# A change to a kernel

A Trainium2 kernel in Tile for eight cores. Each change is traced through the code before it is run; then its result is given, and at the end why.

## The inputs

From the reference program:

~~~python
kernel_name = 'mk_prb_d1_jaxref_r8_c470a9'
~~~

The reference program's inputs, by name, type and shape, before any split over the cores:

~~~text
L0_attn_x: bfloat16 [16, 512, 128]
L0_attn_Wq: bfloat16 [128, 1024]
L0_attn_Wk: bfloat16 [128, 1024]
L0_attn_Wv: bfloat16 [128, 1024]
L0_attn_Wo: bfloat16 [1024, 128]
L0_attn_bo: bfloat16 [128]
L0_attn_rel_pos_bias: bfloat16 [16, 128]
L0_ffn_wqkv: bfloat16 [2, 128, 1536]
L0_ffn_q_scale: bfloat16 [2, 64]
L0_ffn_k_scale: bfloat16 [2, 64]
L0_ffn_wo: bfloat16 [2, 512, 128]
L0_ffn_ln_g: bfloat16 [2, 128]
L0_ffn_ln_b: bfloat16 [2, 128]
L0_ffn_w1: bfloat16 [2, 128, 682]
L0_ffn_b1: bfloat16 [2, 682]
L0_ffn_w2: bfloat16 [2, 341, 128]
L0_ffn_b2: bfloat16 [2, 128]
~~~

## The kernel

This version passes the check below.

~~~python
import numpy as np
import ml_dtypes
from concourse import mybir
import concourse.bass as bass
from concourse.libnrt import PhysicalAddress, get_dma_mask_from_physical, logical_to_physical_core_id
A = mybir.AluOpType
AF = mybir.ActivationFunctionType
BF = mybir.dt.bfloat16
F32 = mybir.dt.float32
NEG = -1e30
RLO, RHI = 1e-30, 1e20
def input_shard_spec():
    return {"L0_attn_x": (("core_a", "core_b", "hbm"), None, None)}
def _consts():
    c = {}
    c["ident"] = np.eye(128)
    c["flip"] = np.eye(128)[::-1]
    c["center"] = np.eye(128) - 1.0 / 128
    c["mean"] = np.full((128, 128), 1.0 / 128)
    r = np.arange(128)[:, None] - 64
    q = np.arange(64)[None, :]
    ok = (r <= q) & (q <= r + 64)
    m = np.where(ok, 0.0, NEG)
    m0 = np.where(ok & (r >= 0), 0.0, NEG)
    c["mask"] = np.concatenate([m0] + [m] * 7, axis=1)
    sel = np.zeros((128, 4, 128))
    for j in range(4):
        for p in range(128):
            for o in range(128):
                if o // 8 == j * 4 + p // 32:
                    sel[p, j, o] = 1.0
    c["sel"] = sel.reshape(128, 512)
    n, dh = 512, 64
    half_idx = np.arange(0, dh, 2, dtype=np.float32)
    inv_freq = (1.0 / 10000.0 ** (half_idx / dh)).astype(np.float32)
    t = np.arange(n, dtype=np.float32)
    fr = t[:, None] * inv_freq[None, :]
    base = (half_idx + 0.4 * dh) / (1.4 * dh)
    power = (t - n // 2) / 32.0
    sc = base[None, :] ** power[:, None]
    cos, sin = np.cos(fr), np.sin(fr)
    for nm, a in (("cq", cos * sc), ("sq", sin * sc), ("ck", cos / sc), ("sk", sin / sc)):
        c[nm] = np.tile(a.T, (4, 1))
    offs, parts, o = {}, [], 0
    for k, v in c.items():
        offs[k] = (o, v.shape[1])
        parts.append(v)
        o += v.shape[1]
    return offs, np.concatenate(parts, axis=1).astype(ml_dtypes.bfloat16)
def _maskq():
    qq = np.arange(64)[:, None]
    r = np.arange(128)[None, :] - 64
    ok = (r <= qq) & (qq <= r + 64)
    m = np.where(ok, 0.0, NEG)
    m0 = np.where(ok & (r >= 0), 0.0, NEG)
    top = np.concatenate([m0, m, m, m], axis=1)
    bot = np.concatenate([m, m, m, m], axis=1)
    return np.concatenate([top, bot], axis=0).astype(ml_dtypes.bfloat16)
def kernel(tc, ins, outs):
    nc = tc.nc
    out = outs[0]
    x = ins["L0_attn_x"]
    offs, cnp = _consts()
    cdram = nc.inline_tensor(cnp, name="kconst")
    mqdram = nc.inline_tensor(_maskq(), name="kmaskq")
    NC = cnp.shape[1]
    SMALL = offs["cq"][0]
    from contextlib import ExitStack
    with ExitStack() as es:
        cp = es.enter_context(tc.sbuf_pool(name="const", bufs=1))
        wp = es.enter_context(tc.sbuf_pool(name="work", bufs=2))
        pA = es.enter_context(tc.psum_pool(name="psA", bufs=4))
        pF = es.enter_context(tc.psum_pool(name="psF", bufs=2))
        cur = [0]
        def atile(shape=(128, 512), dt=F32):
            return pA.tile([*shape], dt, name="a", tag="a")
        def ftile(shape=(128, 512), dt=F32):
            return pF.tile([*shape], dt, name=f"f{cur[0]}", tag=f"f{cur[0]}")
        def nosync(frm, to):
            tc.add_manual_dep(frm, to.name, mybir.DependencyInfo(mybir.DependencyClass.NoSync, mybir.DependencyReason.DATA), reason="table order")
        def act(*a, **k):
            i = nc.scalar.activation(*a, **k)
            ins = getattr(i, "ins", i)
            return ins
        pes = ExitStack()
        pp = pes.enter_context(tc.sbuf_pool(name="pro", bufs=1))
        nc.scalar.preload_act_table_set("natural_log_exp_and_others")
        xt = pp.tile([128, 8, 128], BF, name="xt")
        nc.sync.dma_start(out=xt[:].rearrange("p (b m) c -> p b m c", b=2), in_=x[:, :, :].rearrange("b (p m) c -> p b m c", m=4))
        cs = cp.tile([128, SMALL], BF, name="cs")
        ct = pp.tile([128, NC - SMALL], BF, name="ct")
        nc.scalar.dma_start(out=cs[:, :SMALL], in_=cdram[:, :SMALL])
        def C(k):
            o, n = offs[k]
            return cs[:, o:o + n] if o < SMALL else ct[:, o - SMALL:o - SMALL + n]
        zt = cp.tile([128, 128], BF, name="zt")
        nc.vector.memset(zt[:], 0.0)
        wup = atile()
        for _ in range(9):
            nc.tensor.matmul(wup[:].rearrange("p (k f) -> p k f", k=4), zt[:], zt[:].unsqueeze(1).to_broadcast([128, 4, 128]), start=True, stop=True)
        wraw = []
        wvf = []
        for l in range(2):
            wraw.append(pp.tile([128, 1024], BF, name=f"wraw{l}"))
            wvf.append(cp.tile([128, 512], BF, name=f"wvf{l}"))
        wq = cp.tile([128, 1024], BF, name="wq")
        wk = cp.tile([128, 1024], BF, name="wk")
        wv = cp.tile([128, 1024], BF, name="wv")
        nc.sync.dma_start(out=wraw[0][:], in_=ins["L0_ffn_wqkv"][0, :, 0:1024])
        nc.scalar.dma_start(out=wv[:], in_=ins["L0_attn_Wv"][:, :])
        nc.sync.dma_start(out=wvf[0][:], in_=ins["L0_ffn_wqkv"][0, :, 1024:1536])
        nc.scalar.dma_start(out=wq[:], in_=ins["L0_attn_Wq"][:, :])
        nc.sync.dma_start(out=wk[:], in_=ins["L0_attn_Wk"][:, :])
        nc.sync.dma_start(out=ct[:], in_=cdram[:, SMALL:])
        rows = pp.tile([32, 128], BF, name="rows")
        nc.vector.memset(rows[:], 0.0)
        relb = cp.tile([16, 128], BF, name="relb")
        for ti, nm in enumerate(("L0_ffn_q_scale", "L0_ffn_k_scale")):
            src = ins[nm][:, :].rearrange("l (f d) -> (l f) d", f=2).unsqueeze(1).to_broadcast([4, 4, 32])
            nc.sync.dma_start(out=rows[ti * 4:ti * 4 + 4, :].rearrange("r (h d) -> r h d", h=4), in_=src)
        nc.sync.dma_start(out=rows[8:10, :], in_=ins["L0_ffn_ln_g"][:, :])
        nc.sync.dma_start(out=rows[10:12, :], in_=ins["L0_ffn_ln_b"][:, :])
        nc.sync.dma_start(out=rows[12:14, :], in_=ins["L0_ffn_b2"][:, :])
        b1v = ins["L0_ffn_b1"][:, :].rearrange("l (a j) -> (l a) j", a=2)
        for k, n in enumerate((128, 128, 85)):
            nc.sync.dma_start(out=rows[14 + k * 4:18 + k * 4, 0:n], in_=b1v[:, k * 128:k * 128 + n])
        nc.sync.dma_start(out=relb[:], in_=ins["L0_attn_rel_pos_bias"][:, :])
        nc.sync.dma_start(out=wraw[1][:], in_=ins["L0_ffn_wqkv"][1, :, 0:1024])
        nc.sync.dma_start(out=wvf[1][:], in_=ins["L0_ffn_wqkv"][1, :, 1024:1536])
        w1a = pp.tile([128, 2, 682], BF, name="w1a")
        nc.sync.dma_start(out=w1a[:], in_=ins["L0_ffn_w1"][:, :, :].rearrange("l p c -> p l c"))
        w1s = [w1a[:, 0], w1a[:, 1]]
        wo2, w2s = [], []
        for l in range(2):
            t = cp.tile([128, 4, 128], BF, name=f"wo2{l}")
            nc.sync.dma_start(out=t[:], in_=ins["L0_ffn_wo"][l, :, :].rearrange("(k p) c -> p k c", p=128))
            wo2.append(t)
            t = cp.tile([128, 3, 128], BF, name=f"w2{l}")
            nc.sync.dma_start(out=t[:, 0:2, :], in_=ins["L0_ffn_w2"][l, 0:256, :].rearrange("(k p) c -> p k c", p=128))
            nc.sync.dma_start(out=t[:85, 2, :], in_=ins["L0_ffn_w2"][l, 256:341, :])
            w2s.append(t)
        wo = cp.tile([128, 8, 128], BF, name="wo")
        nc.sync.dma_start(out=wo[:], in_=ins["L0_attn_Wo"][:, :].rearrange("(k p) c -> p k c", p=128))
        bob = cp.tile([128, 2, 128], BF, name="bob")
        nc.sync.dma_start(out=bob[:, 0, :], in_=ins["L0_attn_bo"][:].partition_broadcast(128))
        nc.sync.dma_start(out=bob[:, 1, :], in_=ins["L0_ffn_b2"][1, :].partition_broadcast(128))
        GW = [512, 512]
        gath = [nc.dram_tensor(f"gath{b}", [8, 128, GW[b]], BF) for b in range(2)]
        xcopy = nc.dram_tensor("xcopy", [128, 1024], BF)
        gx = nc.dram_tensor("gx", [8, 128, 1024], BF)
        def zero_gath(b, after):
            flat = gath[b][:, :, :].flatten()
            i = nc.sync.dma_start(out=flat[0:524288].rearrange("(q k f) -> q k f", q=128, f=128), in_=zt[:].unsqueeze(1).to_broadcast([128, 32, 128]))
            nosync(getattr(i, "ins", i), getattr(after, "ins", after))
        ident = C("ident")
        eps5 = cp.tile([128, 1], F32, name="eps5")
        nc.vector.memset(eps5[:], 1e-5)
        eps30 = cp.tile([128, 1], F32, name="eps30")
        nc.vector.memset(eps30[:], 1e-30)
        st = cp.tile([128, 8, 6], F32, name="st")
        mv = cp.tile([128, 8, 2], F32, name="mv")
        lv = cp.tile([128, 8], F32, name="lv")
        rs = cp.tile([128, 8], F32, name="rs")
        xn = pp.tile([128, 8, 128], BF, name="xn")
        xnT = cp.tile([128, 1024], BF, name="xnT")
        hT0 = cp.tile([128, 2, 512], BF, name="hT")
        nc.gpsimd.memset(hT0[64:128, :, 0:1], 0.0)
        def input_norm(b):
            ts = range(b * 4, b * 4 + 4)
            for t in ts:
                nc.vector.bn_stats(out=st[:, t, :], in_=xt[:, t, :])
            for t in ts:
                nc.vector.bn_aggr(out=mv[:, t, :], in_=st[:, t, :])
            act(lv[:, b * 4:b * 4 + 4], mv[:, b * 4:b * 4 + 4, 1], AF.Ln, bias=eps5[:, 0:1])
            act(rs[:, b * 4:b * 4 + 4], lv[:, b * 4:b * 4 + 4], AF.Exp, scale=-0.5)
            for t in ts:
                nc.vector.tensor_scalar(out=xn[:, t, :], in0=xt[:, t, :], scalar1=mv[:, t, 0:1], scalar2=rs[:, t:t + 1],
                                        op0=A.subtract, op1=A.mult)
            xnp = ftile([128, 512], BF)
            for t in ts:
                nc.tensor.transpose(xnp[:, (t - b * 4) * 128:(t - b * 4 + 1) * 128], xn[:, t, :], ident)
            nc.vector.tensor_copy(xnT[:, b * 512:(b + 1) * 512].rearrange("c (p m) -> c p m", m=4), xnp[:].rearrange("c (m p) -> c p m", m=4))
            shift_into(hT0, xnT, b, nc.vector)
        def shift_into(dst, src, b, eng):
            eng.tensor_copy(dst[0:64, b, :], src[0:64, b * 512:(b + 1) * 512])
            eng.tensor_copy(dst[64:128, b, 1:512], src[64:128, b * 512:b * 512 + 511])
        HB = [(0, 128), (128, 128), (256, 85)]
        wqk = []
        tabs = []
        w1p = []
        b1p = []
        for l in range(2):
            wqk.append(cp.tile([128, 2, 2, 2, 128], BF, name=f"wqk{l}"))
            tabs.append(cp.tile([128, 2, 2, 2, 512], BF, name=f"tab{l}"))
        def permute_qk(l):
            for ty in range(2):
                for g in range(2):
                    nc.gpsimd.tensor_copy(
                        wqk[l][:, ty, g].rearrange("p f (h d) -> p f h d", h=4),
                        wraw[l][:, ty * 512 + g * 256:ty * 512 + g * 256 + 256].rearrange("p (h f d) -> p f h d", h=4, f=2))
        def tables(l, eng):
            tt = tabs[l]
            for ty, (cn, sn) in enumerate((("cq", "sq"), ("ck", "sk"))):
                ia, ib = ty * 4 + l * 2, ty * 4 + l * 2 + 1
                for k, nm, v, c in ((0, cn, cv, ia), (0, cn, cv, ib), (1, sn, ncv, ib), (1, sn, cv, ia)):
                    half = 1 if (k == 0) == (c == ib) else 0
                    eng.tensor_scalar(out=tt[:, ty, k, half, :], in0=C(nm), scalar1=v[:, c:c + 1], scalar2=None, op0=A.mult)
        permute_qk(0)
        input_norm(0)
        input_norm(1)
        KP = [cp.tile([128, 2, 2, 576], BF, name=f"KP{b}") for b in range(2)]
        QP = [cp.tile([128, 2, 2, 512], BF, name=f"QP{b}") for b in range(2)]
        VO = [cp.tile([128, 4, 8, 65], BF, name=f"VO{b}") for b in range(2)]
        VE = [cp.tile([128, 4, 8, 65], BF, name=f"VE{b}") for b in range(2)]
        VA = cp.tile([128, 8, 16, 65], BF, name="VA")
        for b in range(2):
            nc.gpsimd.memset(KP[b][:, :, :, 0:64], 0.0)
            nc.gpsimd.memset(VO[b][:, :, :, 64:65], 1.0)
            nc.gpsimd.memset(VE[b][0:64, 0, :, :], 0.0)
        nc.gpsimd.memset(VA[:, :, :, 64:65], 1.0)
        gT2 = cp.tile([128, 3, 2, 512], BF, name="gT")
        rcs = cp.tile([128, 64, 4], F32, name="rcs")
        guard = [False]
        def normalize(o, dst, k):
            rc = rcs[:, k, :].unsqueeze(2)
            nc.vector.reciprocal(rc, o[:, :, 64:65])
            nc.vector.tensor_tensor(out=dst, in0=o[:, :, 0:64], in1=rc.to_broadcast([128, 4, 64]), op=A.mult)
        rnd = {}
        def ffn_qkv(l, b):
            h = hT0[:, b, :]
            XS = {}
            SQS = {}
            for ty in range(2):
                for g in range(2):
                    X = wp.tile([128, 2, 512], BF, name="X", bufs=8)
                    SQ = wp.tile([128, 2, 512], BF, name="SQ", bufs=3)
                    XS[ty, g] = X
                    SQS[ty, g] = SQ
                    for f in range(2):
                        p = ftile()
                        nc.tensor.matmul(p[:], wqk[l][:, ty, g, f, :], h, start=True, stop=True)
                        if f and l == 0 and b == 0:
                            nc.vector.tensor_copy(X[:, f, :], p[:])
                        else:
                            act(X[:, f, :], p[:], AF.Copy)
                    nc.vector.tensor_tensor(out=SQ[:], in0=X[:], in1=X[:], op=A.mult)
                    yield
            pn = ftile()[:]
            i = 0
            for ty in range(2):
                for g in range(2):
                    for f in range(2):
                        nc.tensor.matmul(pn, C("sel")[:, (ty * 2 + g) * 128:(ty * 2 + g + 1) * 128], SQS[ty, g][:, f, :],
                                         start=(i == 0), stop=(i == 7))
                        i += 1
            yield
            act(pn, pn, AF.Ln, bias=eps30[:, 0:1])
            rn = wp.tile([128, 512], BF, name="rn", bufs=2)
            act(rn[:], pn, AF.Exp, scale=-0.5)
            nc.vector.tensor_scalar(out=rn[:], in0=rn[:], scalar1=1e12, scalar2=None, op0=A.min)
            RN = wp.tile([128, 4, 512], BF, name="RN", bufs=1)
            for j in range(4):
                rnd[l, b] = nc.sync.dma_start(out=RN[:, j, :], in_=rn[j * 32:j * 32 + 32:8, :].unsqueeze(1).to_broadcast([4, 32, 512]))
            for m in range(4):
                p = ftile()
                nc.tensor.matmul(p[:], h[:, m * 128:(m + 1) * 128], wvf[l][:], start=True, stop=True)
                act(VO[b][:, m, :, 0:64], p[:].rearrange("p (h d) -> p h d", h=8), AF.Copy)
                yield
            nc.sync.dma_start(out=VE[b][64:128, :], in_=VO[b][0:64, :])
            nc.sync.dma_start(out=VE[b][0:64, 1:4], in_=VO[b][64:128, 0:3])
            for g in range(2):
                for ty in range(2):
                    Xv = XS[ty, g][:]
                    XH = XS[ty, g]
                    eng = nc.gpsimd if g else nc.vector
                    nc.vector.tensor_tensor(out=XH[:], in0=Xv, in1=RN[:, ty * 2 + g:ty * 2 + g + 1, :].to_broadcast([128, 2, 512]), op=A.mult)
                    m1 = wp.tile([128, 2, 512], BF, name="m1", bufs=1)
                    m2 = wp.tile([128, 2, 512], BF, name=f"m2{g}", bufs=1)
                    nc.vector.tensor_tensor(out=m1[:], in0=XH[:], in1=tabs[l][:, ty, 0], op=A.mult)
                    eng.tensor_tensor(out=m2[:], in0=XH[:, ::-1, :], in1=tabs[l][:, ty, 1], op=A.mult)
                    dst = QP[b][:, g] if ty == 0 else KP[b][:, g, :, 64:576]
                    nc.vector.tensor_tensor(out=dst, in0=m1[:], in1=m2[:], op=A.add)
        def ffn_attn(l, b):
            O = wp.tile([128, 4, 512], BF, name="Of", bufs=2)
            Pj = {}
            def sim(g, hp):
                S = [ftile(), ftile()]
                for h in range(2):
                    nc.tensor.matmul(S[h][:], ident, C("mask"), start=True, stop=False)
                for w in range(8):
                    for f in range(2):
                        for hh in range(2):
                            h = hp * 2 + hh
                            nc.tensor.matmul(S[hh][:, w * 64:w * 64 + 64],
                                             KP[b][32 * h:32 * h + 32, g, f, w * 64:w * 64 + 128],
                                             QP[b][32 * h:32 * h + 32, g, f, w * 64:w * 64 + 64],
                                             start=False, stop=(f == 1 and w == 7), tile_position=(32 * h, 0))
                for hh in range(2):
                    P = wp.tile([128, 512], BF, name=f"Pf{b}", bufs=2)
                    act(P[:], S[hh][:], AF.Exp, scale=8.0)
                    Pj[g, hp, hh] = P
            def sim_max(g, hp):
                for hh in range(2):
                    h = hp * 2 + hh
                    S = ftile([128, 4, 128])
                    nc.tensor.matmul(S[:], ident, maskq, start=True, stop=False)
                    for w in range(8):
                        for f in range(2):
                            nc.tensor.matmul(S[(w % 2) * 64:(w % 2) * 64 + 64, w // 2, :],
                                             QP[b][32 * h:32 * h + 32, g, f, w * 64:w * 64 + 64],
                                             KP[b][32 * h:32 * h + 32, g, f, w * 64:w * 64 + 128],
                                             start=False, stop=(f == 1 and w >= 6), tile_position=(32 * h, (w % 2) * 64))
                    mx = wp.tile([128, 4, 1], F32, name="mx", bufs=2)
                    nc.vector.tensor_reduce(out=mx[:, :, 0], in_=S[:], op=A.max, axis=mybir.AxisListType.X)
                    nc.vector.tensor_tensor(out=S[:], in0=S[:], in1=mx[:].to_broadcast([128, 4, 128]), op=A.subtract)
                    E = wp.tile([128, 2, 512], BF, name="SQ", bufs=3)
                    act(E[:, 0, :], S[:].rearrange("p m k -> p (m k)"), AF.Exp, scale=8.0)
                    tp = ftile([128, 512], BF)
                    for m in range(4):
                        nc.tensor.transpose(tp[:, m * 128:(m + 1) * 128], E[:, 0, m * 128:(m + 1) * 128], ident)
                    P = wp.tile([128, 512], BF, name=f"Pf{b}", bufs=2)
                    nc.vector.tensor_copy(P[:], tp[:])
                    Pj[g, hp, hh] = P
            def pv(g, hp):
                for hh in range(2):
                    P = Pj.pop((g, hp, hh))
                    o_ = ftile()
                    nc.tensor.matmul(o_[:], ident, C("mask"), start=True, stop=True)
                    o = o_[:, 0:260].rearrange("p (m d) -> p m d", m=4)
                    hd = g * 4 + hp * 2 + hh
                    for w in range(8):
                        V = VE[b] if w % 2 == 0 else VO[b]
                        nc.tensor.matmul(o[(w % 2) * 64:(w % 2) * 64 + 64, w // 2, :], P[:, w * 64:w * 64 + 64],
                                         V[:, w // 2, hd, :], start=True, stop=True)
                    normalize(o, O[:, :, hd * 64:hd * 64 + 64], 32 + l * 16 + b * 8 + hd)
            js = [(g, hp) for g in range(2) for hp in range(2)]
            for j in js:
                (sim_max if guard[0] else sim)(*j)
                yield
                pv(*j)
                yield
            yield from ffn_o(l, b, O)
        def ffn_o(l, b, O):
            OT = O
            tps = [ftile([128, 2, 512], BF), ftile([128, 2, 512], BF)]
            for k in range(4):
                for m in range(4):
                    nc.tensor.transpose(tps[k // 2][:, k % 2, m * 128:(m + 1) * 128], O[:, m, k * 128:(k + 1) * 128], ident)
            nc.vector.tensor_copy(OT[:, 0:2, :], tps[0][:])
            act(OT[:, 2:4, :], tps[1][:], AF.Copy)
            yield
            y = ftile()[:]
            for k in range(4):
                nc.tensor.matmul(y, wo2[l][:, k, :], OT[:, k, :], start=(k == 0), stop=(k == 3))
            res = xnT if l == 0 else x2T[0]
            nc.vector.tensor_tensor(out=x1[:, b * 512:(b + 1) * 512], in0=y, in1=res[:, b * 512:(b + 1) * 512], op=A.add)
            shift_into(h20, x1, b, nc.vector)
            yield
        h20 = cp.tile([128, 2, 512], BF, name="h2")
        nc.gpsimd.memset(h20[64:128, :, 0:1], 0.0)
        hns = cp.tile([128, 2, 512], BF, name="hns")
        def ffn_ln(l, b):
            hc, va = ftile()[:], ftile()[:]
            nc.tensor.matmul(hc, C("center"), h20[:, b, :], start=True, stop=True)
            sq = wp.tile([128, 512], BF, name="lsq", bufs=1)
            act(sq[:], hc, AF.Square)
            nc.tensor.matmul(va, C("mean"), sq[:], start=True, stop=True)
            act(va, va, AF.Ln, bias=eps5[:, 0:1])
            rstd = wp.tile([128, 512], BF, name="rstd", bufs=1)
            act(rstd[:], va, AF.Exp, scale=-0.5)
            nc.vector.tensor_tensor(out=hns[:, b, :], in0=hc, in1=rstd[:], op=A.mult)
            yield
        def ffn_mlp(l, b):
            gp = None
            for k, (o, n) in enumerate(HB):
                pg = ftile()
                nc.tensor.matmul(pg[:n, :], w1p[l][:, 341 + o:341 + o + n], hns[:, b, :], start=True, stop=True)
                gi = act(gT2[:n, k, b, :], pg[:n, :], AF.Gelu, bias=b1p[l][:n, 3 + k:4 + k])
                if gp is not None:
                    nosync(gi, gp)
                gp = gi
            t = nc.scalar.preload_act_table_set("natural_log_exp_and_others")
            t = getattr(t, "ins", t)
            nosync(t, gi)
            yield
            for k, (o, n) in enumerate(HB):
                pa = ftile()
                nc.tensor.matmul(pa[:n, :], w1p[l][:, o:o + n], hns[:, b, :], start=True, stop=True)
                nc.vector.scalar_tensor_tensor(out=gT2[:n, k, b, :], in0=pa[:n, :], scalar=b1p[l][:n, k:k + 1], in1=gT2[:n, k, b, :],
                                               op0=A.add, op1=A.mult)
            yield
            if l == 0:
                y = ftile()[:]
                for k, (o, n) in enumerate(HB):
                    nc.tensor.matmul(y, w2s[l][:n, k, :], gT2[:n, k, b, :], start=(k == 0), stop=(k == 2))
                nc.vector.scalar_tensor_tensor(out=x2T[0][:, b * 512:(b + 1) * 512], in0=y, scalar=b2f[:, l:l + 1],
                                               in1=x1[:, b * 512:(b + 1) * 512], op0=A.add, op1=A.add)
                shift_into(hT0, x2T[0], b, nc.vector)
                yield
        def attn_v(t):
            for hf in range(2):
                p = atile()
                nc.tensor.matmul(p[:], xnT[:, t * 128:(t + 1) * 128], wv[:, hf * 512:(hf + 1) * 512], start=True, stop=True)
                act(VA[:, t, hf * 8:hf * 8 + 8, 0:64], p[:].rearrange("p (h d) -> p h d", h=8), AF.Copy)
        Ps = {}
        QKs = {}
        def attn_qk(b, pr):
            QK = wp.tile([128, 2, 512], BF, name="QK", bufs=2)
            QKs[b, pr] = QK
            for i, w in enumerate((wq, wk)):
                p = atile()
                nc.tensor.matmul(p[:], w[:, pr * 128:(pr + 1) * 128], xnT[:, b * 512:(b + 1) * 512], start=True, stop=True)
                if i:
                    act(QK[:, i, :], p[:], AF.Copy)
                else:
                    nc.vector.tensor_copy(QK[:, i, :], p[:])
        SEGS = [[(0, 512, 0)], [(1, 384, 0), (3, 128, 384)], [(2, 256, 0)]]
        def attn_s(b, pr, i):
            QK = QKs[b, pr]
            if i == 0:
                Ps[b, pr] = wp.tile([128, 2, 3, 512], BF, name="Pa", bufs=3)
            P = Ps[b, pr]
            S = [atile(), atile()]
            tot = 0
            for kb, n, o in SEGS[i]:
                tot += n
                for h in range(2):
                    nc.tensor.matmul(S[h][:, o:o + n], QK[64 * h:64 * h + 64, 1, kb * 128:(kb + 1) * 128],
                                     QK[64 * h:64 * h + 64, 0, kb * 128:kb * 128 + n], start=True, stop=False)
                for h in range(2):
                    nb = min(n, 256)
                    nc.tensor.matmul(S[h][:, o:o + nb], C("flip"), EB[:, pr * 2 + h, 0:nb], start=False, stop=True)
            for h in range(2):
                act(P[:, h, i, 0:tot], S[h][:, 0:tot], AF.Exp, scale=1.0 / 64)
        def attn_s_max(b, pr):
            QK = QKs[b, pr]
            P = Ps[b, pr] = wp.tile([128, 2, 3, 512], BF, name="Pa", bufs=3)
            B = wp.tile([128, 2, 512], BF, name="X", bufs=8)
            nc.sync.dma_start(out=B[:], in_=bass.AP(tensor=bscr, offset=pr * 2 * 640, ap=[[1, 128], [640, 2], [1, 512]]))
            for h in range(2):
                for qt in range(4):
                    n = (qt + 1) * 128
                    S = atile()
                    nc.tensor.matmul(S[:, 0:n], QK[64 * h:64 * h + 64, 0, qt * 128:n], QK[64 * h:64 * h + 64, 1, 0:n], start=True, stop=False)
                    nc.tensor.matmul(S[:, 0:n], C("flip"), B[:, h, 512 - n:512], start=False, stop=True)
                    mx = wp.tile([128, 4, 1], F32, name="mx", bufs=2)
                    nc.vector.tensor_reduce(out=mx[:, 0:1, 0], in_=S[:, 0:n], op=A.max, axis=mybir.AxisListType.X)
                    nc.vector.tensor_scalar(out=mx[:, 1, :], in0=mx[:, 0, :], scalar1=-1.0 / 64, scalar2=None, op0=A.mult)
                    E = wp.tile([128, 2, 512], BF, name="SQ", bufs=3)
                    act(E[:, 0, 0:n], S[:, 0:n], AF.Exp, scale=1.0 / 64, bias=mx[:, 1, :])
                    tp = atile([128, 512], BF)
                    for kb in range(qt + 1):
                        nc.tensor.transpose(tp[:, kb * 128:(kb + 1) * 128], E[:, 0, kb * 128:(kb + 1) * 128], ident)
                    for kb in range(qt + 1):
                        dst = P[:, h, kb, (qt - kb) * 128:(qt - kb + 1) * 128] if kb < 3 else P[:, h, 1, 384:512]
                        nc.vector.tensor_copy(dst, tp[:, kb * 128:(kb + 1) * 128])
        OAs = {}
        def attn_pv(b, pr, h):
            P = Ps[b, pr]
            if h == 0:
                OAs[b, pr] = wp.tile([128, 4, 128], BF, name="OA", bufs=2)
            else:
                Ps.pop((b, pr))
            OA = OAs[b, pr]
            o = atile([128, 4, 65])
            hd = pr * 2 + h
            for qt in range(4):
                for kb in range(qt + 1):
                    if kb < 3:
                        lt = P[:, h, kb, (qt - kb) * 128:(qt - kb + 1) * 128]
                    else:
                        lt = P[:, h, 1, 384:512]
                    nc.tensor.matmul(o[:, qt, :], lt, VA[:, b * 4 + kb, hd, :], start=(kb == 0), stop=(kb == qt))
            normalize(o, OA[:, :, h * 64:h * 64 + 64], b * 16 + hd)
        def attn_tp(b, pr):
            OA = OAs.pop((b, pr))
            tp = atile([128, 512], BF)
            for m in range(4):
                nc.tensor.transpose(tp[:, m * 128:(m + 1) * 128], OA[:, m, :], ident)
            nc.vector.tensor_copy(OT0[:, pr, :], tp[:])
        ot = [cp.tile([128, GW[b]], BF, name=f"outt{b}") for b in range(2)]
        def attn_out(b):
            y = atile([128, 4, 128])
            for m in range(4):
                for k in range(8):
                    nc.tensor.matmul(y[:, m, :], OT0[:, k, m::4], wo[:, k, :], start=(k == 0), stop=(k == 7))
            nc.vector.tensor_tensor(out=xb[:, b * 4:b * 4 + 4, :], in0=y[:], in1=xb[:, b * 4:b * 4 + 4, :], op=A.add)
        def final(b):
            y = ftile([128, 4, 128])
            for m in range(4):
                ops = [(gT2[:n, k, b, m::4], w2s[1][:n, k, :]) for k, (o, n) in enumerate(HB)]
                ops += [(x1[:, b * 512 + m:(b + 1) * 512:4], ident)]
                for i, (l_, r_) in enumerate(ops):
                    nc.tensor.matmul(y[:, m, :], l_, r_, start=(i == 0), stop=(i == len(ops) - 1))
            nc.vector.tensor_tensor(out=ot[b][:, 0:512].rearrange("p (m c) -> p m c", m=4), in0=y[:], in1=xb[:, b * 4:b * 4 + 4, :], op=A.add)
        cnt = cp.tile([128, 4], F32, name="cnt")
        cntb = cp.tile([128, 2], BF, name="cntb")
        def in_range(v, lo, hi, acc):
            g = wp.tile([128, 256], BF, name="rng", bufs=1)
            n, p = v.shape[1], v.shape[0]
            nc.vector.tensor_scalar(out=g[0:p, 0:n], in0=v, scalar1=lo, scalar2=None, op0=A.is_ge)
            nc.vector.scalar_tensor_tensor(out=g[0:p, 0:n], in0=v, scalar=hi, in1=g[0:p, 0:n], op0=A.is_le, op1=A.mult)
            nc.vector.tensor_reduce(out=acc, in_=g[0:p, 0:n], op=A.add, axis=mybir.AxisListType.X)
        I32 = mybir.dt.int32
        myfl = cp.tile([1, 1], I32, name="myfl")
        fl = cp.tile([1, 8], I32, name="fl")
        nc.vector.memset(fl[:], 0)
        def check_sums():
            in_range(rcs[:].rearrange("p k m -> p (k m)"), RLO, RHI, cnt[:, 0:1])
            nc.vector.tensor_tensor(out=cntb[:, 0:1], in0=cnt[:, 0:1], in1=cnt[:, 1:2], op=A.add)
            bad = ftile([128, 4])
            nc.tensor.matmul(bad[:, 0:1], C("mean"), cntb[:, 0:1], start=True, stop=True)
            nc.vector.tensor_scalar(out=myfl[:], in0=bad[0:1, 0:1], scalar1=272.0, scalar2=-128.0, op0=A.subtract, op1=A.mult)
        pairs = [(b, pr) for b in range(2) for pr in range(8)]
        outdone = [False, False]
        def attn_units():
            attn_qk(*pairs[0])
            yield
            for t in range(4):
                attn_v(t)
                yield
            for i in range(16 + 2):
                prev = pairs[i - 2] if i >= 2 else None
                if i + 1 < 16:
                    attn_qk(*pairs[i + 1])
                    yield
                if i < 16:
                    attn_s(*pairs[i], 0)
                    yield
                if prev:
                    attn_pv(*prev, 0)
                    yield
                if i < 16:
                    attn_s(*pairs[i], 1)
                    yield
                if prev:
                    attn_pv(*prev, 1)
                    yield
                if i < 16:
                    attn_s(*pairs[i], 2)
                    yield
                if prev:
                    b, pr = prev
                    attn_tp(b, pr)
                    yield
                    if pr == 7:
                        attn_out(b)
                        outdone[b] = True
                        yield
                if 2 <= i < 6:
                    attn_v(4 + i - 2)
                    yield
        def ffn_units(b):
            for l in range(2):
                yield from ffn_qkv(l, b)
                yield from ffn_attn(l, b)
                yield from ffn_ln(l, b)
                yield from ffn_mlp(l, b)
        outv = out[:, :, :].rearrange("(r b) (p m) c -> b r p (m c)", b=2, m=4)
        def gather(cc, b):
            for arm in tc.SwitchCoreId([mybir.EngineType.Pool], n=512):
                node = arm.node_id_4
                phys = [logical_to_physical_core_id(arm.logical - arm.logical % 8 + r, node, trn_type="TRN2") for r in range(8)]
                rank = arm.logical % 8
                to = PhysicalAddress.from_phys(phys[0], node_id=node)
                if b:
                    cc.remote_dma(fl[0:1, rank:rank + 1], myfl[:], remote_sem=cc.sems[2], pid=to.pnc, routing_id=to.rid,
                                  dma_engine_mask=get_dma_mask_from_physical(phys[rank], phys[0]))
                cc.remote_dma(gath[b][rank, :, :], ot[b][:], remote_sem=cc.sems[b], pid=to.pnc, routing_id=to.rid,
                              dma_engine_mask=get_dma_mask_from_physical(phys[rank], phys[0]))
                if b == 0:
                    cc.remote_dma(gx[rank, :, :], xcopy[:, :], remote_sem=cc.sems[b], pid=to.pnc, routing_id=to.rid,
                                  dma_engine_mask=get_dma_mask_from_physical(phys[rank], phys[0]))
                if rank == 0:
                    tot = (2 - b) * sum(bin(get_dma_mask_from_physical(p, phys[0])).count("1") for p in phys)
                    if b:
                        cc.wait_inc(cc.sems[2], tot, acquire=[fl[:]])
                    cc.wait_inc(cc.sems[b], tot, acquire=[gath[b][:, :, :]] + ([] if b else [gx[:, :, :]]))
        def store(b):
            i = nc.sync.dma_start(out=outv[b], in_=gath[b][:, :, 0:512])
            after = rnd[1, 1]
            nosync(getattr(i, "ins", i), getattr(after, "ins", after))
        au, f0, f1 = attn_units(), ffn_units(0), ffn_units(1)
        def steps(g, n=1):
            cur[0] = 1 if g is f1 else 0
            for _ in range(n):
                if next(g, "end") == "end":
                    return False
            return True
        steps(f0, 4)
        cvp = atile([128, 32], BF)
        nc.tensor.transpose(cvp[:], rows[:], ident[0:32, 0:32])
        cv = cp.tile([128, 32], F32, name="cv")
        nc.vector.tensor_copy(cv[:], cvp[:])
        ncv = cp.tile([128, 8], F32, name="ncv")
        nc.vector.tensor_scalar(out=ncv[:], in0=cv[:, 0:8], scalar1=-1.0, scalar2=None, op0=A.mult)
        lnbb = cp.tile([128, 2], BF, name="lnbb")
        nc.vector.tensor_copy(lnbb[:], cv[:, 10:12])
        lngf = cv[:, 8:10]
        b2f = cv[:, 12:14]
        tables(0, nc.vector)
        permute_qk(1)
        tables(1, nc.gpsimd)
        for l in range(2):
            bp = atile([128, 6])
            nc.vector.memset(bp[:], 0.0)
            for ag in range(2):
                for k, (o, n) in enumerate(HB):
                    nc.tensor.matmul(bp[:n, ag * 3 + k:ag * 3 + k + 1], w1s[l][:, ag * 341 + o:ag * 341 + o + n],
                                     lnbb[:, l:l + 1], start=True, stop=True)
            bb = cp.tile([128, 6], F32, name=f"b1p{l}")
            nc.vector.tensor_tensor(out=bb[:].rearrange("p (a k) -> p a k", a=2), in0=bp[:].rearrange("p (a k) -> p a k", a=2), in1=cv[:, 14:26].rearrange("p (k l a) -> p l a k", k=3, l=2)[:, l], op=A.add)
            b1p.append(bb)
            t = cp.tile([128, 682], BF, name=f"w1p{l}")
            nc.vector.tensor_scalar(out=t[:], in0=w1s[l], scalar1=lngf[:, l:l + 1], scalar2=None, op0=A.mult)
            w1p.append(t)
        xb = cp.tile([128, 8, 128], F32, name="xb")
        nc.gpsimd.tensor_tensor(out=bob[:, 0, :], in0=bob[:, 0, :], in1=bob[:, 1, :], op=A.add)
        nc.gpsimd.tensor_tensor(out=xb[:], in0=xt[:], in1=bob[:, 0:1, :].to_broadcast([128, 8, 128]), op=A.add)
        nb0 = cp.tile([16, 1], F32, name="nb0")
        nc.vector.tensor_scalar(out=nb0[:], in0=relb[:, 0:1], scalar1=-1.0, scalar2=None, op0=A.mult)
        erow = cp.tile([16, 384], BF, name="erow")
        nc.vector.memset(erow[:, 0:127], NEG)
        nc.vector.memset(erow[:, 255:384], 0.0)
        nc.vector.tensor_scalar(out=erow[:, 127:255], in0=relb[:, ::-1], scalar1=nb0[:, 0:1], scalar2=None, op0=A.add)
        erow_d = erow[:, 127:255]
        escr = nc.dram_tensor("escr", [16, 384], BF)
        nc.sync.dma_start(out=escr[:, :], in_=erow[:])
        EB = cp.tile([128, 16, 256], BF, name="EB")
        hank = bass.AP(tensor=escr, offset=0, ap=[[1, 128], [384, 16], [1, 256]])
        nc.sync.dma_start(out=EB[:], in_=hank)
        pes.close()
        cp2 = es.enter_context(tc.sbuf_pool(name="const2", bufs=1, reuse_waits="tile"))
        x1 = cp2.tile([128, 1024], BF, name="x1T")
        x1T = [x1, x1]
        x2T = [cp2.tile([128, 1024], BF, name="x2T")]
        OT0 = cp2.tile([128, 8, 512], BF, name="OTA")
        OTA = [OT0, OT0]
        nc.vector.memset(cnt[:], 0.0)
        in_range(erow_d, -64.0, 64.0, cnt[0:16, 1:2])
        order = [f0] * 5
        order += [f0, f1] * 60
        nf, na = 125, 120
        fi, ai = 4, 0
        alive = {0: True, 1: True}
        for g in order + [f0, f1] * 20:
            which = 0 if g is f0 else 1
            if alive[which]:
                alive[which] = steps(g)
                fi += alive[which]
            while ai * nf < (fi - 10) * na and steps(au):
                ai += 1
        while not outdone[0]:
            steps(au)
        zero_gath(0, rnd[0, 1])
        zero_gath(1, rnd[0, 1])
        i = nc.sync.dma_start(out=xcopy[:, :], in_=x[:, :, :].flatten().rearrange("(p f) -> p f", p=128))
        nosync(getattr(i, "ins", i), rnd[0, 1].ins)
        cur[0] = 0
        final(0)
        with tc.collective(replica_groups=[list(range(8))], shared_outs=[g_[:, :, :] for g_ in gath + [gx]] + [fl[:]], sems=3) as cc:
            cc.wait_entry_barrier(synchronizes=[g_[:, :, :] for g_ in gath + [gx]] + [fl[:]])
            gather(cc, 0)
            store(0)
            while steps(au):
                pass
            cur[0] = 1
            check_sums()
            final(1)
            gather(cc, 1)
            store(1)
        fi32 = cp2.tile([1, 2], I32, name="fi32")
        nc.vector.tensor_reduce(out=fi32[:, 0:1], in_=fl[:], op=A.max, axis=mybir.AxisListType.X)
        nc.vector.tensor_scalar(out=fi32[:, 1:2], in0=fi32[:, 0:1], scalar1=1.0, scalar2=None, op0=A.min)
        redo = nc.values_load(fi32[0:1, 1:2], min_val=0, max_val=1, skip_runtime_bounds_check_because="the value is a count clamped to 1")
        gxb = gx[:, :, :].rearrange("r p f -> (r p f)").rearrange("(b p m c) -> b p m c", b=16, p=128, m=4)
        outb = out[:, :, :].rearrange("b (p m) c -> b p m c", m=4)
        with tc.If(redo > 0, preferred_fallthrough_block=False):
            guard[0] = True
            cur[0] = 0
            maskq = EB[:, 0:2, :].rearrange("p a b -> p (a b)")
            nc.sync.dma_start(out=maskq, in_=mqdram[:, :])
            brow = wp.tile([128, 2, 512], BF, name="m1", bufs=1)[:].rearrange("p a b -> p (a b)")
            nc.vector.memset(brow[0:16, 512:640], NEG)
            nc.vector.tensor_copy(brow[0:16, 0:384], relb[:, 0:1].to_broadcast([16, 384]))
            nc.vector.tensor_copy(brow[0:16, 384:512], relb[:])
            bscr = nc.dram_tensor("bscr", [16, 640], BF)
            nc.sync.dma_start(out=bscr[:, :], in_=brow[0:16, 0:640])
            with tc.For_i(0, 16, 1) as bi:
                xf_ = wp.tile([128, 2, 512], BF, name="X", bufs=8)
                xf = xf_[:, 0, :].rearrange("p (m c) -> p m c", m=4)
                nf_ = wp.tile([128, 2, 512], BF, name="X", bufs=8)
                nf = nf_[:, 0, :].rearrange("p (m c) -> p m c", m=4)
                nc.sync.dma_start(out=xf, in_=gxb[bass.ds(bi, 1)].rearrange("o p m c -> (o p) m c"))
                nc.gpsimd.tensor_tensor(out=xb[:, 0:4, :], in0=xf, in1=bob[:, 0:1, :].to_broadcast([128, 4, 128]), op=A.add)
                for t in range(4):
                    nc.vector.bn_stats(out=st[:, t, :], in_=xf[:, t, :])
                    nc.vector.bn_aggr(out=mv[:, t, :], in_=st[:, t, :])
                act(lv[:, 0:4], mv[:, 0:4, 1], AF.Ln, bias=eps5[:, 0:1])
                act(rs[:, 0:4], lv[:, 0:4], AF.Exp, scale=-0.5)
                xp = atile([128, 512], BF)
                for t in range(4):
                    nc.vector.tensor_scalar(out=nf[:, t, :], in0=xf[:, t, :], scalar1=mv[:, t, 0:1], scalar2=rs[:, t:t + 1],
                                            op0=A.subtract, op1=A.mult)
                    nc.tensor.transpose(xp[:, t * 128:(t + 1) * 128], nf[:, t, :], ident)
                nc.vector.tensor_copy(xnT[:, 0:512].rearrange("c (p m) -> c p m", m=4), xp[:].rearrange("c (m p) -> c p m", m=4))
                shift_into(hT0, xnT, 0, nc.vector)
                for _ in ffn_units(0):
                    pass
                for t in range(4):
                    attn_v(t)
                for pr in range(8):
                    attn_qk(0, pr)
                    attn_s_max(0, pr)
                    attn_pv(0, pr, 0)
                    attn_pv(0, pr, 1)
                    attn_tp(0, pr)
                attn_out(0)
                final(0)
                nc.sync.dma_start(out=outb[bass.ds(bi, 1)].rearrange("o p m c -> (o p) m c"), in_=ot[0][:].rearrange("p (m c) -> p m c", m=4))
~~~

## The check

Each version is built for the chip and then run in the instruction-level simulator with its race detector on. The run must end, and the outputs must be finite and agree with the reference within bounds. A version can fail by a data race, a semaphore race, a deadlock, NaN or inf, wrong values, a read of memory that it has not written, or a refusal by the build. The simulator fills memory that was never written with NaN and refuses most reads of bytes that still belong to an earlier tile. Tile gives a tile its slot at its first write; tiles of one tag take their slots in the order in which the code first writes them, while other ready work may be reordered; a deadlock over slots is found when the kernel is built.

## Change 1, to the kernel above

~~~diff
--- before.py
+++ after.py
@@ -283,22 +283,37 @@
         def ffn_attn(l, b):
             O = wp.tile([128, 4, 512], BF, name="Of", bufs=2)
             Pj = {}
-            def sim(g, hp):
-                S = [ftile(), ftile()]
-                for h in range(2):
-                    nc.tensor.matmul(S[h][:], ident, C("mask"), start=True, stop=False)
-                for w in range(8):
+            def sim(g, hf):
+                S = [ftile([128, 2, 256]), ftile([128, 2, 256])]
+                for pr in range(2):
+                    nc.tensor.matmul(S[pr][:], ident, C("mask")[:, hf * 256:hf * 256 + 256].unsqueeze(1).to_broadcast([128, 2, 256]), start=True, stop=False)
+                for w in range(4):
+                    ww = hf * 4 + w
                     for f in range(2):
-                        for hh in range(2):
-                            h = hp * 2 + hh
-                            nc.tensor.matmul(S[hh][:, w * 64:w * 64 + 64],
-                                             KP[b][32 * h:32 * h + 32, g, f, w * 64:w * 64 + 128],
-                                             QP[b][32 * h:32 * h + 32, g, f, w * 64:w * 64 + 64],
-                                             start=False, stop=(f == 1 and w == 7), tile_position=(32 * h, 0))
-                for hh in range(2):
-                    P = wp.tile([128, 512], BF, name=f"Pf{b}", bufs=2)
-                    act(P[:], S[hh][:], AF.Exp, scale=8.0)
-                    Pj[g, hp, hh] = P
+                        for h in range(4):
+                            nc.tensor.matmul(S[h // 2][:, h % 2, w * 64:w * 64 + 64],
+                                             KP[b][32 * h:32 * h + 32, g, f, ww * 64:ww * 64 + 128],
+                                             QP[b][32 * h:32 * h + 32, g, f, ww * 64:ww * 64 + 64],
+                                             start=False, stop=(f == 1 and w == 3), tile_position=(32 * h, 0))
+                for pr in range(2):
+                    P = wp.tile([128, 2, 256], BF, name=f"Pf{b}", bufs=2)
+                    act(P[:], S[pr][:], AF.Exp, scale=8.0)
+                    Pj[g, hf, pr] = P
+            def pv(g, hf):
+                for pr in range(2):
+                    P = Pj.pop((g, hf, pr))
+                    o_ = ftile()
+                    o = o_[:, 0:260].rearrange("p (h m d) -> p h m d", h=2, m=2)
+                    hd = g * 4 + pr * 2
+                    for h in range(2):
+                        for w in range(4):
+                            V = VE[b] if w % 2 == 0 else VO[b]
+                            nc.tensor.matmul(o[(w % 2) * 64:(w % 2) * 64 + 64, h, w // 2, :], P[:, h, w * 64:w * 64 + 64],
+                                             V[:, hf * 2 + w // 2, hd + h, :], start=True, stop=True)
+                    rc = rcs[:, 32 + l * 16 + b * 8 + g * 4 + hf * 2 + pr, :].rearrange("p (h m) -> p h m", h=2).unsqueeze(3)
+                    nc.vector.reciprocal(rc, o[:, :, :, 64:65])
+                    dst = O[:, hf * 2:hf * 2 + 2, hd * 64:hd * 64 + 128].rearrange("p m (h d) -> p h m d", h=2)
+                    nc.vector.tensor_tensor(out=dst, in0=o[:, :, :, 0:64], in1=rc.to_broadcast([128, 2, 2, 64]), op=A.mult)
             def sim_max(g, hp):
                 for hh in range(2):
                     h = hp * 2 + hh
@@ -321,11 +336,10 @@
                     P = wp.tile([128, 512], BF, name=f"Pf{b}", bufs=2)
                     nc.vector.tensor_copy(P[:], tp[:])
                     Pj[g, hp, hh] = P
-            def pv(g, hp):
+            def pv_max(g, hp):
                 for hh in range(2):
                     P = Pj.pop((g, hp, hh))
                     o_ = ftile()
-                    nc.tensor.matmul(o_[:], ident, C("mask"), start=True, stop=True)
                     o = o_[:, 0:260].rearrange("p (m d) -> p m d", m=4)
                     hd = g * 4 + hp * 2 + hh
                     for w in range(8):
@@ -337,7 +351,7 @@
             for j in js:
                 (sim_max if guard[0] else sim)(*j)
                 yield
-                pv(*j)
+                (pv_max if guard[0] else pv)(*j)
                 yield
             yield from ffn_o(l, b, O)
         def ffn_o(l, b, O):
~~~

### Trace

1. The hunks, in order.
 - `sim(g, hf)`: the second argument now picks a half of the windows instead of a pair of heads. `S` becomes two `[128, 2, 256]` F32 tiles of tag `f0` or `f1`. The mask matmul reads a 256-column slice, broadcast twice. The inner loop runs `h in range(4)` and writes `S[h // 2][:, h % 2, ...]`. `P` becomes `[128, 2, 256]` under the same tag `Pf{b}`, and the `Pj` key is `(g, hf, pr)`.
 - `pv(g, hf)` is new: one `o_` bank for two heads × four windows, with its own `rcs` row, reciprocal and multiply. The mask matmul into `o_` is absent.
 - The old `pv` becomes `pv_max` and also loses `nc.tensor.matmul(o_[:], ident, C("mask"), start=True, stop=True)`.
 - The caller picks `pv_max` or `pv` by `guard[0]`.

2. Mask. Does the slice give each window its own mask? The constant is `[m0] + [m] * 7`, 64 columns each. For hf=0, columns 0:256 are m0, m, m, m; for hf=1, columns 256:512 are four times m. The broadcast repeats them for the two heads. Output is 2 × 256 = 512 fp32 = 2 KiB, one whole bank, the limit for one matmul. With `start=True` it covers every column and all 128 partitions, so the later `start=False` matmuls accumulate on set bits. Values are right.

3. Operands of the score matmuls. First trip hf=0, w=0, f=0, h=0: K slice partitions 0:32, columns 0:128; Q columns 0:64; output `S[0][:, 0, 0:64]`. Middle trip hf=1, w=1, h=2: ww=5, K columns 320:448, Q columns 320:384, output `S[1][:, 0, 64:128]`. Last trip hf=1, w=3, f=1, h=3: ww=7, K columns 448:576 of 576, Q 448:512, output `S[1][:, 1, 192:256]`. All are in range. Each `tile_position=(32 * h, 0)` agrees with the start partition of its operands.

4. Which row tiles now meet in a bank? In the old loop `h = hp * 2 + hh` wrote `S[hh]`. For hp=0, bank `S[0]` took row tile 0 only and `S[1]` took row tile 32 only; for hp=1 they took 64 and 96. Within a tile, one row tile wrote after the full-array mask.
 In the new loop the issue order at w=0, f=0 is:
 - h=0, row tile 0, into `S[0]` columns 0:64;
 - h=1, row tile 32, into `S[0]` columns 256:320;
 - h=2, row tile 64, into `S[1]` columns 0:64;
 - h=3, row tile 96, into `S[1]` columns 256:320.
 All four write partitions 0:128, hence all four quadrants. `S[0]` is a single 2 KiB bank, so h=0 and h=1 write one bank in the same quadrants, at different columns.

5. Does anything hold h=1 back until h=0 has finished? Both are TensorE instructions. The Trainium skill's page on TensorE says that matmuls in distinct row groups run concurrently, with starts about 4 ns apart. In-order start and end therefore does not separate their writes in time: a 64-column stream takes about 27 ns warm, longer than the offset. Could Tile add a wait? Its account of bank safety says that two TensorE instructions get queue order only, which is enough except across row tiles, and it asks for a separate PSUM tile per row tile. No line in the loop adds a dependency between h=0 and h=1.

6. Is overlap in one bank allowed when the columns differ? The Trainium skill's PSUM page says different row tiles cannot access the same bank at the same time, and that two such writes into one bank × quadrant raise the collision error at four or more fp32 columns per matmul. Here each writes 64 columns. The disjoint columns do not help. The same pair recurs for every w and f (8 times per bank) and for every (g, hf), in both layers and both batches. This suspicion does not close: it is an unordered pair of writes to a PSUM bank.

7. The remaining places. `P` is `[128, 2, 256]` BF, 1024 bytes per partition, equal to the old size; two are allocated per `sim` and both are popped in the following `pv`, so two slots suffice as before.

8. `pv` windows. `V[:, hf * 2 + w // 2, hd + h, :]`: for hf=1, w=3 it gives block 3 of `VO`, equal to ww=7. Heads `hd + h` with hd = g*4 + pr*2 match h = 2*pr + h of `sim`. Outputs at partition 0 or 64 are column tiles with K=128, so no row tiles meet here. h in 0..1 and w in 0..3 fill all 4 × 65 = 260 columns on both partition halves, so every value read is written without the mask matmul. The same count holds in `pv_max`: eight windows fill four blocks on both halves.

9. Normalization. `rcs` row 32 + l*16 + b*8 + g*4 + hf*2 + pr runs through eight rows per (l, b), last 63, so the 256 sums of `check_sums` are still all written. `rc` is `[128, 2, 2, 1]`, and `dst` has strides 64, 512 and 1 after the partition, shape `[128, 2, 2, 64]`; both fit four dims. The multiply has one PSUM input, `o`, and one SBUF input, which VectorE allows. O blocks `hf * 2:hf * 2 + 2` and all columns are covered over g, hf and pr.

10. Weighing. The index changes, masks, sums and slots hold. The row-tile pairing of step 4 is met in the first `sim(0, 0)` of `ffn_attn`, right after the two mask matmuls, and does not depend on how other engines are scheduled, since the two matmuls stand next to each other on one queue. Its wrong sums on hardware would be a consequence, but the detector should meet the bank conflict first. The forecast is a PSUM bank conflict between TensorE writes from row tiles 0 and 32 in `S[0]`.

Verdict before the run: it fails with a data race (chance of passing: 6 in 100).

### Result

The version failed with a data race.

~~~text
concourse.bass_interp.WorkerRaceCondition: Worker process crashed during simulation: 1 (exit code 1), 2 (exit code 1), 3 (exit code 1), 4 (exit code 1), 5 (exit code 1), 6 (exit code 1), 7 (exit code 1), 8 (exit code 1)
Worker 1 raised bass_rust.PsumBankConflict: PSUM bank conflict (core 0): PE WRITE(f0_432) and the earlier PE WRITE(f0_432) both use PSUM bank 4, partitions 0-31, and nothing orders them: the earlier instruction is PE instruction #198 and engine PE is only synchronized with PE instructions through #176. PSUM collision: two Tensor Engine matmuls from different row tiles (stationary operands at SBUF partitions 0 and 32, tiling mode 32x128) write the same PSUM bank quadrant (partitions 0-127 and 0-127) without ordering. The PE array runs different row tiles of one tiling mode concurrently; on trn2 [cut]
Prior Instruction I-436 :  PE Matmult out=[dt.float32@f0_432_set:[[512, 128], [1, 64]]] in=[dt.bfloat16@QP0_237_set:[[2048, 32], [1, 64]], dt.bfloat16@KP0_235_set:[[2304, 32], [1, 128]]] start_tensor_calc=False stop_tensor_calc=False tile_size=(32, 128) tile_position=(0, 0) ldweights=False  layer=timed_kernel
Current Instruction I-437 :  PE Matmult out=[dt.float32@f0_432_set+256:[[512, 128], [1, 64]]] in=[dt.bfloat16@QP0_237_set+65536:[[2048, 32], [1, 64]], dt.bfloat16@KP0_235_set+73728:[[2304, 32], [1, 128]]] start_tensor_calc=False stop_tensor_calc=False tile_size=(32, 128) tile_position=(32, 0) ldweights=False  layer=timed_kernel
Prior Instruction Traceback:
File "kernel.py", line 663, in kernel
alive[which] = steps(g)
File "kernel.py", line 601, in steps
if next(g, "end") == "end":
File "kernel.py", line 570, in ffn_units
yield from ffn_attn(l, b)
File "kernel.py", line 352, in ffn_attn
(
~~~

## Trying a fix

Steps 4 to 6 found it: I-436 at `tile_position` (0, 0) and I-437 at (32, 0) both write `f0_432`, PSUM bank 4, at column offsets 0 and 256, unordered. Each bank needs one row tile, so its two heads must be the `g` pair of one `h`.

~~~diff
--- before.py
+++ after.py
@@ -284,5 +284,5 @@
             O = wp.tile([128, 4, 512], BF, name="Of", bufs=2)
             Pj = {}
-            def sim(g, hf):
+            def sim(hf, hp):
                 S = [ftile([128, 2, 256]), ftile([128, 2, 256])]
                 for pr in range(2):
@@ -291,27 +291,29 @@
                     ww = hf * 4 + w
                     for f in range(2):
-                        for h in range(4):
-                            nc.tensor.matmul(S[h // 2][:, h % 2, w * 64:w * 64 + 64],
-                                             KP[b][32 * h:32 * h + 32, g, f, ww * 64:ww * 64 + 128],
-                                             QP[b][32 * h:32 * h + 32, g, f, ww * 64:ww * 64 + 64],
-                                             start=False, stop=(f == 1 and w == 3), tile_position=(32 * h, 0))
+                        for g in range(2):
+                            for pr in range(2):
+                                h = hp * 2 + pr
+                                nc.tensor.matmul(S[pr][:, g, w * 64:w * 64 + 64],
+                                                 KP[b][32 * h:32 * h + 32, g, f, ww * 64:ww * 64 + 128],
+                                                 QP[b][32 * h:32 * h + 32, g, f, ww * 64:ww * 64 + 64],
+                                                 start=False, stop=(f == 1 and w == 3 and g == 1), tile_position=(32 * h, 0))
                 for pr in range(2):
                     P = wp.tile([128, 2, 256], BF, name=f"Pf{b}", bufs=2)
                     act(P[:], S[pr][:], AF.Exp, scale=8.0)
-                    Pj[g, hf, pr] = P
-            def pv(g, hf):
+                    Pj[hf, hp, pr] = P
+            def pv(hf, hp):
                 for pr in range(2):
-                    P = Pj.pop((g, hf, pr))
+                    P = Pj.pop((hf, hp, pr))
                     o_ = ftile()
-                    o = o_[:, 0:260].rearrange("p (h m d) -> p h m d", h=2, m=2)
-                    hd = g * 4 + pr * 2
-                    for h in range(2):
+                    o = o_[:, 0:260].rearrange("p (g m d) -> p g m d", g=2, m=2)
+                    h = hp * 2 + pr
+                    for g in range(2):
                         for w in range(4):
                             V = VE[b] if w % 2 == 0 else VO[b]
-                            nc.tensor.matmul(o[(w % 2) * 64:(w % 2) * 64 + 64, h, w // 2, :], P[:, h, w * 64:w * 64 + 64],
-                                             V[:, hf * 2 + w // 2, hd + h, :], start=True, stop=True)
-                    rc = rcs[:, 32 + l * 16 + b * 8 + g * 4 + hf * 2 + pr, :].rearrange("p (h m) -> p h m", h=2).unsqueeze(3)
+                            nc.tensor.matmul(o[(w % 2) * 64:(w % 2) * 64 + 64, g, w // 2, :], P[:, g, w * 64:w * 64 + 64],
+                                             V[:, hf * 2 + w // 2, g * 4 + h, :], start=True, stop=True)
+                    rc = rcs[:, 32 + l * 16 + b * 8 + hf * 4 + h, :].rearrange("p (g m) -> p g m", g=2).unsqueeze(3)
                     nc.vector.reciprocal(rc, o[:, :, :, 64:65])
-                    dst = O[:, hf * 2:hf * 2 + 2, hd * 64:hd * 64 + 128].rearrange("p m (h d) -> p h m d", h=2)
+                    dst = O[:, hf * 2:hf * 2 + 2, :].rearrange("p m (g x) -> p g m x", g=2)[:, :, :, h * 64:h * 64 + 64]
                     nc.vector.tensor_tensor(out=dst, in0=o[:, :, :, 0:64], in1=rc.to_broadcast([128, 2, 2, 64]), op=A.mult)
             def sim_max(g, hp):
~~~

After the mask, each `S[pr]` receives only row tile 32 * (hp * 2 + pr), as the passing kernel's banks did. Four banks for four row tiles would exceed the two slots of a tag, so only two tiles alternate. Heads `g * 4 + h`, eight `rcs` rows per batch and layer, and all of `O` remain covered. The remaining risk is the strided `dst`, the broadcast mask, or a fault hidden by the dropped mask write in `pv`. Chance of passing: 85 in 100.

The patched version passed the check.

The run confirms that one row tile per bank removes the conflict; the patched version was not run on a chip. This cures the fault, with no wait added between the score matmuls. It gives up the rotation over four row tiles, and the first `sim` now needs both `g` halves. "Each bank needs one row tile" is too strong: an ordering between the writes of two row tiles would also do. The printed result does not show whether `pv_max`, which is used only under `tc.If(redo > 0, ...)`, was executed at all.

## Why change 1 failed

The Trainium skill's PSUM page decides the case: different row tiles may not access one PSUM bank at the same time, and software must order them; disjoint columns do not help. Before the change, `h = hp * 2 + hh` with `S[hh]` gave each bank the row tile of one head. A chip would be harmed too: that page measured error 1004 for such writes at four or more fp32 columns, and these have 64.

The trace in hindsight. The forecast was right. Steps 4 to 6 decided it, and they hold. The result settles the doubt in step 5 about an inserted wait: there was none. Recounted: 512 fp32 fill 2 KiB, there are eight (w, f) pairs per bank, K columns end at 576, `rcs` rows end at 63, and 4 × 65 = 260. Steps 8 and 9, on the new `pv` and its normalization, were not run to an outcome in the failing version. The patched version keeps that `pv` with other head indices and without the mask matmul into `o_`, and it passed; this supports the coverage argument of step 8 for `pv`.

To carry over. When a change regroups matmuls that carry different `tile_position` rows, list for each PSUM bank the row tiles that write it; two row tiles of one tiling mode in one PSUM bank quadrant need an ordering, even at disjoint columns.
